# Expert gate-bias broadcast moved from a DMA to TensorE matmuls and ScalarE copies, with buffers and queues rearranged around it

A Trainium2 kernel in raw Bass, reviewed for correctness before it was run.

## The reference

~~~python
import numpy as np
import jax
import jax.numpy as jnp
def _softmax(x, axis=-1):
    return jax.nn.softmax(x, axis=axis)
def _gelu(x):
    return jax.nn.gelu(x, approximate=True)
def _silu(x):
    return jax.nn.silu(x)
def _sigmoid(x):
    return jax.nn.sigmoid(x)
def _layernorm(x, axis=-1, eps=1e-05):
    m = jnp.mean(x, axis=axis, keepdims=True)
    v = jnp.var(x, axis=axis, keepdims=True)
    return (x - m) / jnp.sqrt(v + eps)
def _scatter_add(tgt, idx, src, axis=0):
    return tgt.at[idx].add(src)
def _segment_sum(src, seg, n):
    return jax.ops.segment_sum(src, seg, n)
kernel_name = 'mk_metaformer_d1_conv_nhwc1024_r4_d81d26'
def setup_inputs(seed: int=0):
    np.random.seed(seed)
    _w = jnp.asarray
    def _rec_inputs():
        import jax
        import jax.numpy as jnp
        _gk = jax.random.key(seed)
        x = -0.000125 + 0.9999 * jax.random.normal(jax.random.fold_in(_gk, 1), (1, 64, 32, 256), jnp.float32)
        return x
    x = _rec_inputs()
    def _L0_conv_setup():
        import jax, jax.numpy as jnp
        import numpy as np
        H = 8
        EPS = 1e-05
        def _ln(x, g, b):
            m = jnp.mean(x, axis=-1, keepdims=True)
            v = jnp.mean((x - m) ** 2, axis=-1, keepdims=True)
            return (x - m) * jax.lax.rsqrt(v + EPS) * g + b
        key = jax.random.key(seed)
        B, d_m, n, L, p_d = (1, 64, 32, 256, 32)
        ks = jax.random.split(key, 12)
        s = 0.02
        return {'msa': jax.random.normal(ks[0], (B, d_m, n, L), jnp.float32), 'pairs': jax.random.normal(ks[1], (B, n, n, p_d), jnp.float32), 'ln_m_g': jnp.ones((d_m,), jnp.float32), 'ln_m_b': jnp.zeros((d_m,), jnp.float32), 'ln_p_g': jnp.ones((p_d,), jnp.float32), 'ln_p_b': jnp.zeros((p_d,), jnp.float32), 'Wq': jax.random.normal(ks[2], (d_m, d_m), jnp.float32) * s, 'Wk': jax.random.normal(ks[3], (d_m, d_m), jnp.float32) * s, 'Wv': jax.random.normal(ks[4], (d_m, d_m), jnp.float32) * s, 'Wg': jax.random.normal(ks[5], (d_m, d_m), jnp.float32) * s, 'bg': jnp.zeros((d_m,), jnp.float32), 'Wb': jax.random.normal(ks[6], (p_d, H), jnp.float32) * s, 'Wo': jax.random.normal(ks[7], (d_m, d_m), jnp.float32) * s, 'bo': jnp.zeros((d_m,), jnp.float32)}
    _L0_conv_all = _L0_conv_setup()
    _L0_conv_in = {k: v for k, v in _L0_conv_all.items() if k in ('pairs', 'ln_m_g', 'ln_m_b', 'ln_p_g', 'ln_p_b', 'Wq', 'Wk', 'Wv', 'Wg', 'bg', 'Wb', 'Wo', 'bo')}
    del _L0_conv_all
    def _L0_ffn_setup():
        import jax, jax.numpy as jnp
        import numpy as np
        TOP_K = 2
        key = jax.random.key(seed)
        ks = jax.random.split(key, 8)
        B, S, D, I, E = (4, 512, 256, 512, 8)
        scale = 0.02
        return {'hidden_states': jax.random.normal(ks[0], (B, S, D), dtype=jnp.float32), 'router_w': jax.random.normal(ks[1], (D, E), dtype=jnp.float32) * scale, 'router_b': jnp.zeros((E,), dtype=jnp.float32), 'gate_w': jax.random.normal(ks[2], (E, D, I), dtype=jnp.float32) * scale, 'gate_b': jnp.zeros((E, I), dtype=jnp.float32), 'up_w': jax.random.normal(ks[3], (E, D, I), dtype=jnp.float32) * scale, 'up_b': jnp.zeros((E, I), dtype=jnp.float32), 'down_w': jax.random.normal(ks[4], (E, I, D), dtype=jnp.float32) * scale, 'down_b': jnp.zeros((E, D), dtype=jnp.float32)}
    _L0_ffn_all = _L0_ffn_setup()
    _L0_ffn_in = {k: v for k, v in _L0_ffn_all.items() if k in ('router_w', 'router_b', 'gate_w', 'gate_b', 'up_w', 'up_b', 'down_w', 'down_b')}
    del _L0_ffn_all
    return {'x': x, 'L0_conv_pairs': _L0_conv_in['pairs'], 'L0_conv_ln_m_g': _L0_conv_in['ln_m_g'], 'L0_conv_ln_m_b': _L0_conv_in['ln_m_b'], 'L0_conv_ln_p_g': _L0_conv_in['ln_p_g'], 'L0_conv_ln_p_b': _L0_conv_in['ln_p_b'], 'L0_conv_Wq': _L0_conv_in['Wq'], 'L0_conv_Wk': _L0_conv_in['Wk'], 'L0_conv_Wv': _L0_conv_in['Wv'], 'L0_conv_Wg': _L0_conv_in['Wg'], 'L0_conv_bg': _L0_conv_in['bg'], 'L0_conv_Wb': _L0_conv_in['Wb'], 'L0_conv_Wo': _L0_conv_in['Wo'], 'L0_conv_bo': _L0_conv_in['bo'], 'L0_ffn_router_w': _L0_ffn_in['router_w'], 'L0_ffn_router_b': _L0_ffn_in['router_b'], 'L0_ffn_gate_w': _L0_ffn_in['gate_w'], 'L0_ffn_gate_b': _L0_ffn_in['gate_b'], 'L0_ffn_up_w': _L0_ffn_in['up_w'], 'L0_ffn_up_b': _L0_ffn_in['up_b'], 'L0_ffn_down_w': _L0_ffn_in['down_w'], 'L0_ffn_down_b': _L0_ffn_in['down_b']}
def reference(x, L0_conv_pairs, L0_conv_ln_m_g, L0_conv_ln_m_b, L0_conv_ln_p_g, L0_conv_ln_p_b, L0_conv_Wq, L0_conv_Wk, L0_conv_Wv, L0_conv_Wg, L0_conv_bg, L0_conv_Wb, L0_conv_Wo, L0_conv_bo, L0_ffn_router_w, L0_ffn_router_b, L0_ffn_gate_w, L0_ffn_gate_b, L0_ffn_up_w, L0_ffn_up_b, L0_ffn_down_w, L0_ffn_down_b):
    import jax
    import jax.numpy as jnp
    def _L0_conv_ref(msa, pairs, ln_m_g, ln_m_b, ln_p_g, ln_p_b, Wq, Wk, Wv, Wg, bg, Wb, Wo, bo):
        import jax, jax.numpy as jnp
        import numpy as np
        H = 8
        EPS = 1e-05
        def _ln(x, g, b):
            m = jnp.mean(x, axis=-1, keepdims=True)
            v = jnp.mean((x - m) ** 2, axis=-1, keepdims=True)
            return (x - m) * jax.lax.rsqrt(v + EPS) * g + b
        B, d_m, n, L = msa.shape
        dh = d_m // H
        sqrt_c = jnp.sqrt(jnp.asarray(dh, msa.dtype))
        x = _ln(jnp.transpose(msa, (0, 3, 2, 1)), ln_m_g, ln_m_b)
        p = _ln(pairs, ln_p_g, ln_p_b)
        bias = jnp.transpose(jnp.einsum('bijc,ch->bijh', p, Wb), (0, 3, 1, 2))[:, None]
        def heads(y):
            return jnp.transpose(y.reshape(B, L, n, H, dh), (0, 1, 3, 2, 4))
        q = heads(x @ Wq)
        k = heads(x @ Wk)
        v = heads(x @ Wv)
        g = jax.nn.sigmoid(heads(x @ Wg + bg))
        scores = jnp.einsum('blhnd,blhmd->blhnm', q, k) / sqrt_c + bias
        w = jax.nn.softmax(scores, axis=-1)
        attn = g * jnp.einsum('blhnm,blhmd->blhnd', w, v)
        attn = jnp.transpose(attn, (0, 1, 3, 2, 4)).reshape(B, L, n, d_m)
        out = attn @ Wo + bo
        return jnp.transpose(out, (0, 3, 2, 1))
    def _L0_ffn_ref(hidden_states, router_w, router_b, gate_w, gate_b, up_w, up_b, down_w, down_b):
        import jax, jax.numpy as jnp
        import numpy as np
        TOP_K = 2
        B, S, D = hidden_states.shape
        E = router_w.shape[1]
        x = hidden_states.reshape(-1, D)
        T = x.shape[0]
        logits = x @ router_w + router_b
        probs = jax.nn.softmax(logits, axis=-1)
        top_v, top_i = jax.lax.top_k(probs, TOP_K)
        top_v = top_v / jnp.sum(top_v, axis=-1, keepdims=True)
        weights = jnp.zeros((T, E), dtype=x.dtype).at[jnp.arange(T)[:, None], top_i].set(top_v)
        gate = jnp.einsum('td,edi->eti', x, gate_w) + gate_b[:, None, :]
        up = jnp.einsum('td,edi->eti', x, up_w) + up_b[:, None, :]
        h = jax.nn.silu(gate) * up
        expert_out = jnp.einsum('eti,eid->etd', h, down_w) + down_b[:, None, :]
        y = jnp.einsum('te,etd->td', weights, expert_out)
        return y.reshape(B, S, D)
    def _gn(v, G=32, eps=1e-05):
        B_, H_, W_, C_ = v.shape
        g = v.reshape(B_, H_, W_, G, C_ // G)
        m = jnp.mean(g, axis=(1, 2, 4), keepdims=True)
        s = jnp.var(g, axis=(1, 2, 4), keepdims=True)
        return ((g - m) / jnp.sqrt(s + eps)).reshape(v.shape)
    def _ln_c(v, eps=1e-06):
        m = jnp.mean(v, axis=-1, keepdims=True)
        s = jnp.var(v, axis=-1, keepdims=True)
        return (v - m) / jnp.sqrt(s + eps)
    def _ln_t(v, eps=1e-05):
        m = jnp.mean(v, axis=-1, keepdims=True)
        s = jnp.var(v, axis=-1, keepdims=True)
        return (v - m) / jnp.sqrt(s + eps)
    def _to_tokens(v):
        B_, H_, W_, C_ = v.shape
        return v.reshape(B_, H_ * W_, C_)
    def _from_tokens(t, like):
        return t.reshape(like.shape)
    x = x + _L0_conv_ref(_ln_c(x), L0_conv_pairs, L0_conv_ln_m_g, L0_conv_ln_m_b, L0_conv_ln_p_g, L0_conv_ln_p_b, L0_conv_Wq, L0_conv_Wk, L0_conv_Wv, L0_conv_Wg, L0_conv_bg, L0_conv_Wb, L0_conv_Wo, L0_conv_bo)
    t = _to_tokens(x)
    t = t + _L0_ffn_ref(_ln_t(t), L0_ffn_router_w, L0_ffn_router_b, L0_ffn_gate_w, L0_ffn_gate_b, L0_ffn_up_w, L0_ffn_up_b, L0_ffn_down_w, L0_ffn_down_b)
    x = _from_tokens(t, x)
    return x
_drawn_inputs = setup_inputs
def setup_inputs(seed=0):
    import zlib
    import numpy as np
    out = dict(_drawn_inputs(seed))
    spreads = {'L0_conv_ln_m_g': (1.0, 0.6),
     'L0_conv_ln_m_b': (0.0, 0.8),
     'L0_conv_ln_p_g': (1.0, 0.6),
     'L0_conv_ln_p_b': (0.0, 0.8),
     'L0_conv_bg': (0.0, 0.8),
     'L0_conv_bo': (0.0, 0.1),
     'L0_ffn_router_b': (0.0, 0.1),
     'L0_ffn_gate_b': (0.0, 0.8),
     'L0_ffn_up_b': (0.0, 0.8),
     'L0_ffn_down_b': (0.0, 0.1)}
    factors = {'L0_conv_pairs': 8.0,
     'L0_conv_Wq': 8.0,
     'L0_conv_Wk': 8.0,
     'L0_conv_Wv': 8.0,
     'L0_conv_Wg': 8.0,
     'L0_conv_Wb': 8.0,
     'L0_conv_Wo': 8.0,
     'L0_ffn_gate_w': 3.21,
     'L0_ffn_up_w': 3.181,
     'L0_ffn_down_w': 3.036}
    for name, (base, spread) in spreads.items():
        noise = np.random.default_rng([zlib.crc32(name.encode()), seed]).standard_normal(out[name].shape)
        drawn = base * np.exp(spread * noise) if base else spread * noise
        out[name] = jnp.asarray(drawn.astype(out[name].dtype))
    for name, factor in factors.items():
        out[name] = (out[name] * factor).astype(out[name].dtype)
    return out
~~~

## The kernel before

This version passed the check below.

Parts that the change does not touch are left out, as marked.

~~~python
import concourse.bass as bass
from concourse import mybir
from contextlib import ExitStack
D_MODEL = 64
N_SEQ = 32
L_COL = 256
HEADS = 8
D_HEAD = D_MODEL // HEADS
P_DIM = 32
EXPERTS = 8
FF = 512
P = 128
N_HALF = N_SEQ // 2
QUADS = N_HALF // 4
L_HALF = L_COL // 2
GROUP = 4
CHUNK = 16
PAIR = 2 * CHUNK
PAIRS = L_COL // PAIR
TOK = CHUNK * N_SEQ
VCOL = D_HEAD + 1
Q_SCALE = float(D_HEAD) ** -0.5
TOKENS = D_MODEL * N_SEQ
TILES = TOKENS // P
TOP_K = 2
SLOTS = P
BLOCKS = (TOKENS * TOP_K + EXPERTS * (SLOTS - 1)) // SLOTS
BODY = (BLOCKS - 3) // 4
W_EXP = 2 * 2 * FF + (FF // P) * L_COL
W_PIECE = W_EXP // 3
ASSIGN = TILES * TOP_K
PIECES = 4
PIECE = ASSIGN // PIECES
ROW = L_COL + EXPERTS
EPS_COL = 1e-6
EPS_TOK = 1e-5
def build(nc, x, pairs, ln_m_g, ln_m_b, ln_p_g, ln_p_b, Wq, Wk, Wv, Wg, bg, Wb, Wo, bo,
          router_w, router_b, gate_w, gate_b, up_w, up_b, down_w, down_b, out):
    fp32, fp16, i32 = mybir.dt.float32, mybir.dt.float16, mybir.dt.int32
    ALU, ACT, AX = mybir.AluOpType, mybir.ActivationFunctionType, mybir.AxisListType
    ctx = ExitStack()
    with ctx:
        def sb(name, shape, dt=fp32):
            return ctx.enter_context(nc.sbuf_tensor(name, shape, dt))
        def sem(name):
            return ctx.enter_context(nc.semaphore(name))
        x_rows = sb("x_rows", [P, N_HALF, L_COL])
        z_stack = sb("z_stack", [P, L_COL, N_SEQ], fp16)
        w_exp = sb("w_exp", [P, EXPERTS * 2 * W_EXP], fp16)
        w_stage = sb("w_stage", [P, 3, W_PIECE])
        kq = sb("kq", [P, GROUP * TOK + 2 * TOK])
        z_two = sb("z_two", [P, 2, PAIR * N_SEQ], fp16)
        s_exp = sb("s_exp", [P, 2, 2, TOK])
        e_t = sb("e_t", [P, 2, 2, TOK])
        v_t = sb("v_t", [P, 2, 8 * HEADS * GROUP * VCOL])
        gate = sb("gate", [P, 2, 2 * 4 * D_MODEL])
        g_pre = sb("g_pre", [P, 2 * 4 * D_MODEL])
        att_n = sb("att_n", [P, 4, 2, D_MODEL])
        att_t = sb("att_t", [P, TOK])
        v_flat = v_t[:].rearrange("p a b -> p (a b)")
        proj, att = (kq[:, (GROUP + i) * TOK:(GROUP + i + 1) * TOK] for i in range(2))
        q_hi, q_lo, k_hi, k_lo = (z_two[:, i, TOK * k:TOK * (k + 1)] for i in range(2) for k in range(2))
        ident = sb("ident", [P, P])
        ident_h = sb("ident_h", [P, P], fp16)
        ones_h = sb("ones_h", [P, P], fp16)
        w_hi = sb("w_hi", [P, 4 * D_MODEL], fp16)
        w_lo = sb("w_lo", [P, 4 * D_MODEL], fp16)
        bias_t = sb("bias_t", [64, 2 * P], fp16)
        pick = sb("pick", [64, P], fp16)
        head_mask = sb("head_mask", [P, GROUP])
        kb_head = sb("kb_head", [P, GROUP])
        small = sb("small", [P, 218])
        tok_s = sb("tok_s", [P, 2, 4, 32])
        pair_c = sb("pair_c", [P, 64])
        small_i = sb("small_i", [P, 2], i32)
        maxes = sb("maxes", [P, 2, 2 * CHUNK])
        rden = sb("rden", [P, 2, 32])
        wo_half2 = sb("wo_half2", [P, 2, D_MODEL])
        center = gate[:, 1, 0:P]
        before = k_lo[:, 384:512]
        banks = ctx.enter_context(nc.psum_tensor("bank", [P, 8, 512], fp32))
        bank = [banks[:, i, :] for i in range(8)]
        order = (0, 2, 1, 3)
        stages = [(h, q) for h in range(2) for q in order]
        stacked = [bank[k] for k in range(QUADS)] + [bank[6 + k % 2] for k in range(QUADS)]
        et_flat = e_t[:].rearrange("p a b c -> p (a b c)")
        se_flat = s_exp[:].rearrange("p a b c -> p (a b c)")
        k_exp = kq[:, 0:GROUP * TOK].rearrange("p (h t) -> p h t", h=GROUP)
        q_sb = [kq[:, GROUP * TOK + TOK * i:GROUP * TOK + TOK * (i + 1)] for i in range(2)]
        z_pair = [z_two[:, i, :] for i in range(2)]
        qe_words = kq[:, 0:GROUP * TOK]
        ve_flat = v_flat[:, 8 * TOK:]
# ... lines 93 to 97 left out
        x_col = [[t[:, n, :] for n in range(4)] for t in x_col]
        x_col.append([t[:, L_COL * n:L_COL * (n + 1)] for t in (gate[:, 0, :], att_t) for n in range(2)])
        squares = [se_flat[:, TOK * k:TOK * (k + 1)] for k in range(QUADS)]
        z_tok = [kq[:, TOK * k:TOK * (k + 1)] for k in range(QUADS)]\
            + [et_flat[:, TOK * k:TOK * (k + 1)] for k in range(QUADS)]
        z_parts = [spare[0][:, TOK * k:TOK * (k + 1)] for k in range(6)]\
            + [z_words[:, TOK * k:TOK * (k + 1)] for k in range(2)]
        z_parts = [z.bitcast(fp16).rearrange("p (t s d) -> p t s d", t=8, s=2) for z in z_parts]
        w_raw = par_flat[:, 0:256]
        w_fold = par_flat[:, 256:512]
        pr = [spare[1][:, 256 * i:256 * (i + 1)].rearrange("p (i c) -> p i c", c=P_DIM) for i in range(2)]
        pair_g, pair_b = pair_c[:, 0:1], pair_c[:, 1:2]
        wb_sb = pair_c[:, 2:10]
        pair_mv = pair_c[:, 16:32].rearrange("p (j s) -> p j s", s=2)
        pair_sd, pair_r, pair_t = (pair_c[:, 32 + 8 * i:40 + 8 * i] for i in range(3))
        eps_col, eps_tok = pair_c[:, 12:13], pair_c[:, 13:14]
        bn_pair = g_pre[:, 320:368].rearrange("p (j s) -> p j s", s=6)
        bn = g_pre[:, 0:96].rearrange("p (n s) -> p n s", s=6)
        bn2 = g_pre[:, 128:320].rearrange("p (n s) -> p n s", s=12)
        mv = small[:, 0:32].rearrange("p (n s) -> p n s", s=2)
        neg_mean = g_pre[:, 96:112]
        g_col, b_col, bo_col, bg_col, qb_col, kb_col, vb_col, gb_col = (small[:, 144 + i:145 + i] for i in range(8))
        v_tile = [v_t[:, i, :].rearrange("p (t h b c) -> p t h b c", t=8, h=HEADS, b=GROUP) for i in range(2)]
        N_TABLES = 13
        N_CONST, N_PAR, N_CENTER, N_ONES, N_PREP = 10, 18, 7, 2 + 2 * 4, 1 + 1 + 1 + 1 + 2
        var_col, sd_col, rs_col, tmp_col = (small[:, 32 + 16 * i:48 + 16 * i] for i in range(4))
        sd_tok = small[:, 96:112]
        sum_tok, sd_all, rs_tok, tmp_tok = ([tok_s[:, h, i, :] for h in range(2)] for i in range(4))
        rw_sb = small[:, 192:208].rearrange("p (c e) -> p c e", c=2)
        rb_row = small[:, 208:216]
        spare_row = small[:, 216:217]
        minus_mean = gate[:, 1, P:2 * P]
        wo_half = g_pre[:, 128:192]
        z_flat = z_stack[:].rearrange("p l n -> p (l n)")
        z_stack_v = z_stack[:].rearrange("p (a l) (h n) -> p a l h n", a=2, h=2)
        xn = z_stack[:].rearrange("p l n -> p (l n)").bitcast(fp32).rearrange("p (n l) -> p n l", n=N_HALF)
        gate_b_all = x_rows[:].rearrange("p n l -> p (n l)")
        up_b_all = v_flat[:, 0:EXPERTS * FF]
        down_b_all = et_flat
        x_t = [[half[:, TOK * k:TOK * k + TOK] for k in range(4)] for half in (qe_words, se_flat)]
        ws_flat = w_stage[:].rearrange("p k w -> p (k w)")
        def two(flat, at, size, dt=None, parts=None):
# ... lines 140 to 144 left out
            return out2
        xg = two(ws_flat, 0, ROW)
        x_hi = two(ve_flat, 0, P, fp16, 2)
        x_lo = two(ve_flat, 256, P, fp16, 2)
        y_sum = two(ws_flat, 1024, L_COL)
        yw = two(ws_flat, 1536, L_COL)
        h_sb = two(ws_flat, 2048, FF)
        g_sum = two(se_flat, 0, FF)
        g_silu = two(se_flat, 1024, FF)
        u_sum = [proj, att]
        h_hi = two(qe_words, 0, FF // 2, fp16, 4)
        h_lo = two(qe_words, 512, FF // 2, fp16, 4)
        r_place = se_flat.bitcast(fp16).rearrange("p (c t a) -> p c t a", c=PIECES, a=PIECE)
        r_values = gate[:].rearrange("p a b -> p (a b)")[:, 400:].bitcast(fp16).rearrange("p (t a) -> p t a", a=ASSIGN)
        r_dense, r_share = (ws_flat[:, 2048 + 128 * i:2048 + 128 * (i + 1)].rearrange("p (n e) -> p n e", n=TILES)
                            for i in range(2))
        r_iota128 = att_t[:, 0:128].bitcast(i32)
# ... lines 162 to 200 left out
                count[0] += 1
                eng.wait_ge(signal, count[0])
                return count[0]
            return step
        names = """
            const_p const_v z_in0 z_in1 dve_step x_in0 x_in1 x_in2 x_in3 par_in pairs_in pair_par_in r_in
            w_in0 w_in1 w_in2 w_prep ones_ready pair_v pool_pair root_out table_loaded
            stats_ready mean_ready negm_ready xcol_dve xcol_act cen_ready sq_ready sum_ready pair_stats
            ztok_ready zhi_ready zlo_pool zlo_dve ztr_ready zst_act zst_dve
            pe_prep pe_bias vec_copied bias_high bias_copied
            q_ps k_ps v_ps g_ps s_ps av_ps at_ps wo_ps
            q_ready k_ready max_ready sub_ready exp_ready et_ready v_ready
            rden_ready norm_ready gate_ready gate_one gated_ready x1_ready w_hi_done w_hi_pool w_lo_done
            rw_ready rt_ps rt_sb logit_ps lt_ready lt_ps rs_ready xn_act xn_pool rows_out x1_out
            route_p sel_ready route_ps shift_ready prob_ready den_ready wfirst_ready w_ready
            dense_out values_ready place_ready tab_ps gather_ready tables_ready bias_rows up_rows zero_ready pad_out
            x_got0 x_got1 share_ready xt_ps xh_ready xl_ready gu_ps gadd_ready silu_ready uadd_ready
            h_ready ht_ps hh_ready hl_ready y_ps yadd_ready y_ready y_landed0 y_landed1 landed_ready""".split()
        s = {n: sem(n) for n in names}
        token_rows = nc.dram_tensor("token_rows", (TOKENS, ROW), fp32, kind="Internal").ap()
        r_view = token_rows.rearrange("(d h n) l -> h d n l", h=2, n=N_HALF)
        block = ctx.enter_context(nc.Block())
        x_view = x[0].rearrange("d (h n) l -> h d n l", h=2)
        @block.sync
        def _(sp):
            for q in range(QUADS):
                for h in range(2):
                    sp.dma_start(x_rows[64 * h:64 * h + 64, 4 * q:4 * q + 4, :],
                                 x_view[h, :, 4 * q:4 * q + 4, :]).then_inc(s[f"x_in{q}"], 16)
            for h in range(2):
                rows = slice(64 * h, 64 * h + 64)
                for k, w in enumerate((Wq, Wk, Wv, Wg)):
                    sp.dma_start(w_raw[rows, 64 * k:64 * k + 64], w).then_inc(s["par_in"], 16)
                for col, v in ((g_col, ln_m_g), (b_col, ln_m_b), (bo_col, bo), (bg_col, bg)):
                    sp.dma_start(col[rows, :], v.rearrange("(d a) -> d a", a=1)).then_inc(s["par_in"], 16)
                sp.dma_start(wo_half[rows, :], Wo).then_inc(s["par_in"], 16)
            sp.dma_start(rw_sb, router_w.rearrange("(c p) e -> p c e", p=P)).then_inc(s["r_in"], 16)
            sp.dma_start(rb_row, router_b.partition_broadcast(P)).then_inc(s["r_in"], 16)
            def load_weights(e):
                parts = (gate_w[e].rearrange("(c p) i -> p c i", p=P), up_w[e].rearrange("(c p) i -> p c i", p=P),
                         down_w[e].rearrange("(c p) l -> p c l", p=P))
                for k in range(3):
                    if e >= 1:
                        if k < 2:
                            sp.wait_ge(s["w_hi_done"], 2 * (e - 1) + k + 1)
                        sp.wait_ge(s["w_lo_done"], 3 * (e - 1) + k + 1)
                    c = 2 if k < 2 else 4
                    sp.dma_start(w_stage[:, k, :].rearrange("p (c i) -> p c i", c=c),
                                 parts[k]).then_inc(s[f"w_in{k}"], 16)
            def copy_tokens(j):
                if j == 4:
                    sp.wait_ge(s["zst_dve"], 3)
                    sp.wait_ge(s["zst_act"], QUADS + 1)
                if j >= 4:
# ... lines 255 to 266 left out
            o_view = out[0:TOKENS, :].rearrange("(d h n) l -> h d n l", h=2, n=N_HALF)
            up_rows = up_b.rearrange("e i -> (e i)")
            for part in range(2):
                if part == 1:
                    sp.wait_ge(s["av_ps"], 2 * PAIRS)
                    for k in range(2):
                        half = slice(EXPERTS * FF // 2 * k, EXPERTS * FF // 2 * (k + 1))
                        sp.dma_start(up_b_all[:, half], up_rows[half].partition_broadcast(P)).then_inc(s["up_rows"], 16)
                sp.wait_ge(s["x1_ready"], 1 + PAIRS // 2 * (part + 1))
                cols = slice(L_HALF * part, L_HALF * (part + 1))
                for h in range(2):
                    sp.dma_start(o_view[h, :, :, cols], x_rows[64 * h:64 * h + 64, :, cols])\
                        .then_inc(s["x1_out"], 16)
            sp.wait_ge(s["zero_ready"], 1)
            sp.dma_start(out[TOKENS:TOKENS + SLOTS, :], ws_flat[:, 0:L_COL]).then_inc(s["pad_out"], 16)
            sp.dma_start(down_b_all, down_b.rearrange("e l -> (e l)").partition_broadcast(P)).then_inc(s["bias_rows"], 16)
            for part in range(2):
                if part == 0:
                    sp.wait_ge(s["xn_act"], TILES // 2)
                else:
                    sp.wait_ge(s["xn_act"], TILES - 4)
                    sp.wait_ge(s["xn_pool"], 4)
                tiles = slice(TILES // 2 * part, TILES // 2 * (part + 1))
                for h in range(2):
                    sp.dma_start(r_view[h, :, tiles, 0:L_COL], xn[64 * h:64 * h + 64, tiles, :])\
                        .then_inc(s["rows_out"], 16)
            sp.wait_ge(s["x1_out"], 64)
            sp.wait_ge(s["rt_ps"], 2 * (TILES // 4))
            sp.dma_start(gate_b_all, gate_b.rearrange("e i -> (e i)").partition_broadcast(P)).then_inc(s["bias_rows"], 16)
            sp.wait_ge(s["x1_out"], 64)
            sp.wait_ge(s["pad_out"], 16)
            for i in range(2):
                sp.wait_ge(s[f"y_landed{i}"], 16 * ((BLOCKS + 1 - i) // 2))
        @block.gpsimd
        def _(pool):
            const = steps(pool, s["const_p"])
            def eye(t):
                const(pool.memset(t, 0.0))
                const(pool.affine_select(out=t, in_=t, compare_op=ALU.not_equal, fill=1.0, base=0,
                                         pattern=[[-1, t.shape[1]]], channel_multiplier=1))
            eye(ident[:])
            eye(ident_h[:])
            for h in range(2):
                rows = pick[32 * h:32 * h + 32, :].rearrange("p (u n) -> p u n", u=4)
# ... lines 311 to 314 left out
            const(pool.iota(small_i[:, 0:1], pattern=[[0, 1]], base=0, channel_multiplier=1))
            mean_b = pair_mv[:, :, 0:1].broadcast_to([P, 8, P_DIM])
            rstd_b = pair_r.unsqueeze(2).broadcast_to([P, 8, P_DIM])
            pair = steps(pool, s["pool_pair"])
            pool.wait_ge(s["pair_stats"], 16)
# ... lines 320 to 398 left out
            for n in range(TILES - 4, TILES):
                pool.tensor_scalar(xn[:, n, :], x_rows[:, n, :], mv[:, n, 0:1], rs_col[:, n:n + 1],
                                   ALU.subtract, ALU.mult).then_inc(s["xn_pool"], 1)
            pool.wait_ge(s["prob_ready"], 1)
            pool.tensor_scalar(r_den, r_exp, 1.0, None, ALU.add).then_inc(s["den_ready"], 1)
# ... lines 404 to 412 left out
            pool.wait_ge(s["rows_out"], 64)
            pool.wait_ge(s["dense_out"], 32)
            pool.wait_ge(s["x1_out"], 64)
            pool.wait_ge(s["pad_out"], 16)
            pool.wait_ge(s["gather_ready"], 1)
            def gather(b):
                if b >= 2:
# ... lines 420 to 442 left out
        def _(pe):
            def keep_warm(count, free_bank=bank[7]):
                for _ in range(count):
                    pe.matmul(free_bank[:], ident_h[:], ones_h[:].unsqueeze(1).broadcast_to([P, 4, P]),
# ... lines 447 to 601 left out
            project(0, z, first=True)
            keep_warm(12, bank[3])
            scores(0, 0, first=True)
            pe.wait_ge(s["ztok_ready"], 2 * QUADS)
            values(0, z)
            gates(0, z)
            for k in range(QUADS, 2 * QUADS):
                stack_tokens(k)
            pe_step(0, 0, first=True)
            with pe.Fori(0, PAIRS // 2 - 1) as i:
                pe_step(2 * i + 1, 1)
                pe_step(2 * i + 2, 0)
            def router_tokens(c, k):
                if c == 1:
                    pe.wait_ge(s["rt_sb"], k + 1)
                for t in range(4):
                    mm = pe.transpose(bank[k][:, P * t:P * t + P], x_rows[:, 4 * k + t, P * c:P * c + P], ident[:])
                mm.then_inc(s["rt_ps"], 1)
            def router_logits(c, k):
                pe.wait_ge(s["rt_sb"], 4 * c + k + 1)
                mm = pe.matmul(bank[4][32 * k:32 * k + 32, :], rw_pad[:, c, :], x_t[c][k], start=(c == 0),
                               stop=(c == 1), skip_group_check=True)
                if c == 1 and k == 3:
                    mm.then_inc(s["logit_ps"], 1)
# ... lines 626 to 639 left out
            router_logits(0, 3)
            keep_warm(4, bank[5])
            project_out(PAIRS - 1)
            keep_warm(4, bank[5])
            pe.wait_ge(s["x1_ready"], 1 + PAIRS)
            router_tokens(1, 0)
            router_tokens(1, 1)
            router_logits(1, 0)
            router_tokens(1, 2)
            router_logits(1, 1)
            router_tokens(1, 3)
            router_logits(1, 2)
            router_logits(1, 3)
            pe.wait_ge(s["lt_ready"], 1)
            for k in range(4):
                mm = pe.transpose(bank[6][:, P * k:P * k + P], logit_t[:, P * k:P * k + P], ident[:])
            mm.then_inc(s["lt_ps"], 1)
            pe.wait_ge(s["sel_ready"], 1)
            pe.matmul(bank[3][:, 128:136], ones_h[:], r_incl[:, TILES - 1:EXPERTS * TILES:TILES], start=True, stop=True)
            pe.matmul(bank[3][:, 0:128], before, r_sel, start=True, stop=False, skip_group_check=True)
            pe.matmul(bank[3][:, 0:128], ones_h[:], r_incl, start=False, stop=True, skip_group_check=True)\
                .then_inc(s["route_ps"], 1)
            pe.wait_ge(s["wfirst_ready"], 1)
            keep_warm(8)
            pe.wait_ge(s["values_ready"], 1)
            for a in range(ASSIGN):
                if a % PIECE == 0:
                    pe.wait_ge(s["place_ready"], a // PIECE + 1)
                mm = pe.matmul(bank[4][:, 0:BLOCKS], r_place[:, a // PIECE, :, a % PIECE], r_values[:, :, a], start=(a == 0),
                               stop=(a == ASSIGN - 1))
            mm.then_inc(s["tab_ps"], 1)
            keep_warm(21)
            GU = [[bank[0], bank[1]], [bank[2], bank[3]]]
            XT, HT, YB = bank[4], bank[5], bank[6]
            expert_reg = [pe.alloc_register(f"pe_expert{i}") for i in range(2)]
            def load_expert(b, par):
                pe.reg_load(expert_reg[par], t_expert[0:1, bass.ds(b, 1)])
            def weights_of(par):
                return pe.snap(expert_reg[par], min_val=0, max_val=EXPERTS - 1) * (2 * W_EXP)
            def tokens_in(turn, par, first=False):
                b = 2 * turn + par
                pe.wait_ge(s[f"x_got{par}"], 16 * (turn + 1))
                if not first:
                    pe.wait_ge(s["xl_ready"], b)
                for c in range(2):
                    mm = pe.transpose(XT[:, P * c:P * c + P], xg[par][:, P * c:P * c + P], ident[:])
                mm.then_inc(s["xt_ps"], 1)
            def hidden(b, par, k, e, first=False):
# ... lines 688 to 692 left out
                for xs, w in ((x_hi, 0), (x_hi, 1), (x_lo, 0)):
                    for c in range(2):
                        mm = pe.matmul(GU[par][k][:], xs[par][:, c, :],
                                       w_exp[:, w * W_EXP + k * W_PIECE + c * FF:][:, bass.ds(e, FF)],
                                       start=(n == 0), stop=(n == 5))
                        n += 1
                mm.then_inc(s["gu_ps"], 1)
            def hidden_turned(b, par, first=False):
# ... lines 701 to 703 left out
                for c in range(4):
                    mm = pe.transpose(HT[:, P * c:P * c + P], h_sb[par][:, P * c:P * c + P], ident[:])
                mm.then_inc(s["ht_ps"], 1)
            def down(b, par, e, first=False):
# ... lines 708 to 711 left out
                for hs, w in ((h_hi, 0), (h_hi, 1), (h_lo, 0)):
                    if hs is h_lo:
                        pe.wait_ge(s["hl_ready"], b + 1)
                    for c in range(4):
                        mm = pe.matmul(YB[:, 0:L_COL], hs[par][:, c, :],
                                       w_exp[:, w * W_EXP + 2 * W_PIECE + c * L_COL:][:, bass.ds(e, L_COL)],
                                       start=(n == 0), stop=(n == 11))
                        n += 1
                mm.then_inc(s["y_ps"], 1)
            def pe_block(turn, par, first=False, more=2):
                b = 2 * turn + par
                if more >= 1:
                    e1 = weights_of(1 - par)
                    hidden(b + 1, 1 - par, 0, e1, first=first)
                hidden_turned(b, par, first=first)
                if more >= 1:
                    hidden(b + 1, 1 - par, 1, e1, first=first)
                e0 = weights_of(par)
                if more >= 2:
                    load_expert(b + 2, par)
                    tokens_in(turn + 1, par)
                down(b, par, e0, first=first)
            pe.wait_ge(s["tables_ready"], 1)
            load_expert(0, 0)
            load_expert(1, 1)
            tokens_in(0, 0, first=True)
            keep_warm(4)
            e0 = weights_of(0)
            hidden(0, 0, 0, e0, first=True)
            tokens_in(0, 1)
            hidden(0, 0, 1, e0, first=True)
            pe_block(0, 0, first=True)
            with pe.Fori(0, BODY) as i:
                pe_block(2 * i, 1)
                pe_block(2 * i + 1, 0)
                pe_block(2 * i + 1, 1)
                pe_block(2 * i + 2, 0)
            pe_block(2 * BODY, 1, more=1)
            pe_block(2 * BODY + 1, 0, more=0)
        @block.scalar
        def _(act):
            for i in range(4):
                rows = slice(32 * i, 32 * i + 32)
# ... lines 755 to 777 left out
            def high_parts(k):
                act.wait_ge(s["ztok_ready"], k + 1)
                act.activation(z_parts[k][:, :, 0, :], z_tok[k].rearrange("p (t d) -> p t d", t=8),
                               ACT.Copy).then_inc(s["zhi_ready"], 1)
            def stack_out(k):
                h, q = stages[k]
                act.wait_ge(s["ztr_ready"], k + 1)
                act.activation(z_stack_v[:, h, :, :, 4 * q:4 * q + 4],
                               stacked[k].bitcast(fp16).rearrange("p (i h l) -> p l h i", i=4, h=2),
                               ACT.Copy).then_inc(s["zst_act"], 1)
            def bias_high():
                act.wait_ge(s["pe_bias"], 1)
                bias_v = bias_t[0:32, :].rearrange("p (h i) -> p h i", i=N_SEQ)
                for i in range(4):
                    rows, cols = slice(32 * i, 32 * i + 32), slice(8 * i, 8 * i + 8)
                    act.activation(bias_v[:, :, cols], bank[6][rows, 0:64].rearrange("p (h i) -> p h i", i=8),
                                   ACT.Copy).then_inc(s["bias_high"], 1)
            bias_high()
            for k in range(QUADS):
# ... lines 797 to 804 left out
            def values_out(j):
# ... lines 806 to 810 left out
                for u in range(GROUP):
                    rows = slice(32 * u, 32 * u + 32)
                    act.activation(v_tile[j % 2][rows, :, :, u, 0:D_HEAD],
                                   bank[4][rows, :].rearrange("p (t h c) -> p t h c", t=8, h=HEADS),
                                   ACT.Copy).then_inc(s["v_ready"], 1)
            def gate_tanh(j):
                act.wait_ge(s["g_ps"], j + 1)
# ... lines 818 to 839 left out
            def weights_high(e, k):
                act.wait_ge(s[f"w_in{k}"], 16 * (e + 1))
                act.activation(w_exp[:, bass.ds(e * 2 * W_EXP + k * W_PIECE, W_PIECE)], w_stage[:, k, :],
                               ACT.Copy).then_inc(s["w_hi_done"], 1)
            def act_step(j):
                more = j + 1 < PAIRS
# ... lines 846 to 868 left out
            def tokens_out(c, k):
                act.wait_ge(s["rt_ps"], 4 * c + k + 1)
                act.activation(x_t[c][k], bank[k][:], ACT.Copy).then_inc(s["rt_sb"], 1)
            tokens_out(0, 0)
            tokens_out(0, 1)
# ... lines 874 to 878 left out
            act.activation(sd_tok[:, 1:2], eps_tok, ACT.Sqrt).then_inc(s["table_loaded"], 1)
            tokens_out(1, 0)
            tokens_out(1, 1)
            tokens_out(1, 2)
            tokens_out(1, 3)
            act.wait_ge(s["mean_ready"], 2 * TILES)
            act.activation(sd_col, mv[:, :, 1], ACT.Sqrt, bias=eps_tok).then_inc(s["root_out"], 1)
            act.wait_ge(s["logit_ps"], 1)
            act.activation(logit_t, bank[4][:], ACT.Copy).then_inc(s["lt_ready"], 1)
            act.wait_ge(s["rs_ready"], 1)
            for n in range(TILES - 4):
                normalised(n)
            act.wait_ge(s["shift_ready"], 1)
            act.activation(r_exp, r_exp, ACT.Exp).then_inc(s["prob_ready"], 1)
            act.activation(sd_tok[:, 1:2], eps_tok, ACT.Silu).then_inc(s["table_loaded"], 1)
            act.wait_ge(s["w_ready"], 4)
            for h in range(2):
                act.dma_start(r_view[h, :, :, L_COL:ROW], r_dense[64 * h:64 * h + 64, :, :]).then_inc(s["dense_out"], 16)
            act.wait_ge(s["tables_ready"], 1)
            def tokens_high(b, par, first=False):
                act.wait_ge(s["xt_ps"], b + 1)
                if not first:
                    act.wait_ge(s["gu_ps"], 2 * (b - 1))
                act.activation(x_hi[par], bank[4][:, 0:L_COL].rearrange("p (c t) -> p c t", c=2),
                               ACT.Copy).then_inc(s["xh_ready"], 1)
            def share_of(b):
                e = act.value_load(t_expert[0:1, b:b + 1], min_val=0, max_val=EXPERTS - 1)
                act.activation(t_weight[:, b:b + 1], xg[b % 2][:, L_COL:][:, bass.ds(e, 1)], ACT.Copy)\
                    .then_inc(s["share_ready"], 1)
            def silu(b, par, first=False):
                act.wait_ge(s["gadd_ready"], b + 1)
                if not first:
                    act.wait_ge(s["h_ready"], b - 1)
                act.activation(g_silu[par], g_sum[par], ACT.Silu).then_inc(s["silu_ready"], 1)
            def hidden_high(b, par, first=False):
                act.wait_ge(s["ht_ps"], b + 1)
                act.activation(h_hi[par], bank[5][:].rearrange("p (c t) -> p c t", c=4),
                               ACT.Copy).then_inc(s["hh_ready"], 1)
            def weigh(b, par, first=False):
                act.wait_ge(s["yadd_ready"], b + 1)
                act.wait_ge(s["share_ready"], b + 1)
                if b >= 2:
                    act.wait_ge(s[f"y_landed{b % 2}"], 16 * (b // 2))
                act.activation(yw[par], y_sum[par], ACT.Copy, scale=t_weight[:, bass.ds(b, 1)])\
                    .then_inc(s["y_ready"], 1)
            def act_block(b, par, first=False, more=2):
# ... lines 925 to 930 left out
                weigh(b, par, first=first)
            tokens_high(0, 0, first=True)
            share_of(0)
            tokens_high(1, 1, first=True)
            share_of(1)
            silu(0, 0, first=True)
            act_block(0, 0, first=True)
            for b in range(1, BLOCKS - 2):
                act_block(b, b % 2)
# ... lines 940 to 942 left out
        def _(dve):
# ... lines 944 to 1196 left out
            dve.tensor_tensor(values, values, tid_h.unsqueeze(1).unsqueeze(1).broadcast_to(by_token), ALU.mult)\
                .then_inc(s["values_ready"], 1)
            for c in range(PIECES):
                dve.tensor_tensor(r_place[:, c], r_count,
                                  r_p[:, PIECE * c:PIECE * (c + 1)].unsqueeze(1).broadcast_to([P, P, PIECE]),
                                  ALU.is_equal).then_inc(s["place_ready"], 1)
            dve.wait_ge(s["tab_ps"], 1)
            tok = bank[4][:, 0:BLOCKS]
            empty = r_tab[:, 128:128 + BLOCKS]
            dve.tensor_scalar(t_gather, tok, -1.0, 0.0, ALU.add, ALU.max).then_inc(s["gather_ready"], 1)
            step(dve.tensor_scalar(empty, tok, 0.0, spare_row, ALU.is_equal, ALU.mult))
            step(dve.scalar_tensor_tensor(out=t_scatter, in0=empty, scalar=-1.0, in1=tok, op0=ALU.add, op1=ALU.add))
# ... lines 1209 to 1211 left out
            dve.tensor_scalar(t_expert, r_tab[:, 0:BLOCKS], EXPERTS - 1.0, None, ALU.min)\
                .then_inc(s["tables_ready"], 1)
            dve.wait_ge(s["tables_ready"], 1)
            before_e, past = r_tab[:, 40:40 + BLOCKS], r_tab[:, 80:80 + BLOCKS]
            halves, ints = [r_tab[:, 168 + 40 * i:168 + 40 * i + BLOCKS] for i in range(2)], r_ints[:, 128:128 + BLOCKS]
            step(dve.tensor_tensor(r_ecmp, r_ecmp, r_nb.unsqueeze(1).broadcast_to([P, BLOCKS, EXPERTS]), ALU.mult))
            step(dve.tensor_reduce(before_e, r_ecmp, AX.X, ALU.add))
            step(dve.tensor_scalar(past, iota_f[:, 0:BLOCKS], r_cum[:, EXPERTS - 1:EXPERTS], 0.0, ALU.subtract, ALU.max))
# ... lines 1220 to 1225 left out
            def tokens_low(b, par, first=False):
                dve.wait_ge(s["xh_ready"], b + 1)
                dve.tensor_tensor(x_lo[par], bank[4][:, 0:L_COL].rearrange("p (c t) -> p c t", c=2), x_hi[par],
                                  ALU.subtract).then_inc(s["xl_ready"], 1)
            def expert_of(b):
                return dve.value_load(t_expert[0:1, bass.ds(b, 1)], min_val=0, max_val=EXPERTS - 1)
            def gate_bias(b, par, e, first=False):
                dve.wait_ge(s["gu_ps"], 2 * b + 1)
                if not first:
                    dve.wait_ge(s["silu_ready"], b - 1)
                dve.tensor_tensor(g_sum[par], bank[2 * par][:], gate_b_all[:, bass.ds(e * FF, FF)], ALU.add)\
                    .then_inc(s["gadd_ready"], 1)
            def up_bias(b, par, e, first=False):
                dve.wait_ge(s["gu_ps"], 2 * b + 2)
                dve.tensor_tensor(u_sum[par], bank[2 * par + 1][:], up_b_all[:, bass.ds(e * FF, FF)], ALU.add)\
                    .then_inc(s["uadd_ready"], 1)
            def gated(b, par, first=False):
# ... lines 1243 to 1251 left out
            def down_bias(b, par, e, first=False):
                dve.wait_ge(s["y_ps"], b + 1)
                dve.tensor_tensor(y_sum[par], bank[6][:, 0:L_COL], down_b_all[:, bass.ds(e * L_COL, L_COL)], ALU.add)\
                    .then_inc(s["yadd_ready"], 1)
            def dve_block(b, par, first=False, more=2):
                if more >= 1:
                    e1 = expert_of(b + 1)
                    gate_bias(b + 1, 1 - par, e1, first=first)
                hidden_low(b, par)
                if more >= 1:
                    up_bias(b + 1, 1 - par, e1)
                if more >= 2:
                    tokens_low(b + 2, par)
                if more >= 1:
                    gated(b + 1, 1 - par, first=first)
                down_bias(b, par, expert_of(b), first=first)
            tokens_low(0, 0)
            tokens_low(1, 1)
            e0 = expert_of(0)
            dve.wait_ge(s["bias_rows"], 32)
            gate_bias(0, 0, e0, first=True)
            dve.wait_ge(s["up_rows"], 32)
            up_bias(0, 0, e0)
            gated(0, 0, first=True)
            dve_block(0, 0, first=True)
            with dve.Fori(0, BODY) as i:
                for k in range(4):
                    dve_block(4 * i + k + 1, (k + 1) % 2)
            dve_block(BLOCKS - 2, 1, more=1)
            dve_block(BLOCKS - 1, 0, more=0)
_INS = ['x', 'L0_conv_pairs', 'L0_conv_ln_m_g', 'L0_conv_ln_m_b', 'L0_conv_ln_p_g', 'L0_conv_ln_p_b', 'L0_conv_Wq',
        'L0_conv_Wk', 'L0_conv_Wv', 'L0_conv_Wg', 'L0_conv_bg', 'L0_conv_Wb', 'L0_conv_Wo', 'L0_conv_bo',
        'L0_ffn_router_w', 'L0_ffn_router_b', 'L0_ffn_gate_w', 'L0_ffn_gate_b', 'L0_ffn_up_w', 'L0_ffn_up_b',
        'L0_ffn_down_w', 'L0_ffn_down_b']
def kernel(**inputs):
# ... lines 1287 to 1292 left out
    for name in _INS:
        a = _np.ascontiguousarray(inputs[name])
        arrays[f"in_{name}_dram"] = a
        args.append(nc.dram_tensor(f"in_{name}_dram", a.shape, _mybir.dt.from_np(a.dtype), kind="ExternalInput").ap())
    args.append(nc.dram_tensor("out_dram", (TOKENS + SLOTS, L_COL), _mybir.dt.float32, kind="ExternalOutput").ap())
    build(nc, *args)
    r = _run(nc, [arrays], core_ids=[0])
    return r.results[0]["out_dram"][:TOKENS].reshape(1, D_MODEL, N_SEQ, L_COL)
~~~

## The change

The gate bias of the eight experts must stand on all 128 partitions before the expert loop. Instead of a late 128-fold broadcast DMA, the kernel loads the eight rows early into `gate_rows`. TensorE replicates each row with a one-hot matmul while it would otherwise be warming up, and ScalarE copies the PSUM banks into `gate_b_all`. The share write to DRAM moves from ScalarE's queue to SP's, and `rden` moves into `tok_s` to free SBUF for the new rows.

~~~diff
--- before.py
+++ after.py
@@ -30,8 +30,9 @@
 W_PIECE = W_EXP // 3
 ASSIGN = TILES * TOP_K
 PIECES = 4
 PIECE = ASSIGN // PIECES
+GATE_BANK = (0, 1, 2, 5, 7, 6, 2, 3)
 ROW = L_COL + EXPERTS
 EPS_COL = 1e-6
 EPS_TOK = 1e-5
 def build(nc, x, pairs, ln_m_g, ln_m_b, ln_p_g, ln_p_b, Wq, Wk, Wv, Wg, bg, Wb, Wo, bo,
@@ -72,10 +73,10 @@
         small = sb("small", [P, 218])
         tok_s = sb("tok_s", [P, 2, 4, 32])
         pair_c = sb("pair_c", [P, 64])
         small_i = sb("small_i", [P, 2], i32)
+        gate_rows = sb("gate_rows", [EXPERTS, FF])
         maxes = sb("maxes", [P, 2, 2 * CHUNK])
-        rden = sb("rden", [P, 2, 32])
         wo_half2 = sb("wo_half2", [P, 2, D_MODEL])
         center = gate[:, 1, 0:P]
         before = k_lo[:, 384:512]
         banks = ctx.enter_context(nc.psum_tensor("bank", [P, 8, 512], fp32))
@@ -115,8 +116,9 @@
         bn = g_pre[:, 0:96].rearrange("p (n s) -> p n s", s=6)
         bn2 = g_pre[:, 128:320].rearrange("p (n s) -> p n s", s=12)
         mv = small[:, 0:32].rearrange("p (n s) -> p n s", s=2)
         neg_mean = g_pre[:, 96:112]
+        rden = tok_s[:, 0, 0:2, :]
         g_col, b_col, bo_col, bg_col, qb_col, kb_col, vb_col, gb_col = (small[:, 144 + i:145 + i] for i in range(8))
         v_tile = [v_t[:, i, :].rearrange("p (t h b c) -> p t h b c", t=8, h=HEADS, b=GROUP) for i in range(2)]
         N_TABLES = 13
         N_CONST, N_PAR, N_CENTER, N_ONES, N_PREP = 10, 18, 7, 2 + 2 * 4, 1 + 1 + 1 + 1 + 2
@@ -212,9 +214,9 @@
             q_ready k_ready max_ready sub_ready exp_ready et_ready v_ready
             rden_ready norm_ready gate_ready gate_one gated_ready x1_ready w_hi_done w_hi_pool w_lo_done
             rw_ready rt_ps rt_sb logit_ps lt_ready lt_ps rs_ready xn_act xn_pool rows_out x1_out
             route_p sel_ready route_ps shift_ready prob_ready den_ready wfirst_ready w_ready
-            dense_out values_ready place_ready tab_ps gather_ready tables_ready bias_rows up_rows zero_ready pad_out
+            dense_out values_ready place_ready tab_ps gather_ready tables_ready rows_in gb_ps gb_ready bias_rows up_rows zero_ready pad_out
             x_got0 x_got1 share_ready xt_ps xh_ready xl_ready gu_ps gadd_ready silu_ready uadd_ready
             h_ready ht_ps hh_ready hl_ready y_ps yadd_ready y_ready y_landed0 y_landed1 landed_ready""".split()
         s = {n: sem(n) for n in names}
         token_rows = nc.dram_tensor("token_rows", (TOKENS, ROW), fp32, kind="Internal").ap()
@@ -235,8 +237,9 @@
                     sp.dma_start(col[rows, :], v.rearrange("(d a) -> d a", a=1)).then_inc(s["par_in"], 16)
                 sp.dma_start(wo_half[rows, :], Wo).then_inc(s["par_in"], 16)
             sp.dma_start(rw_sb, router_w.rearrange("(c p) e -> p c e", p=P)).then_inc(s["r_in"], 16)
             sp.dma_start(rb_row, router_b.partition_broadcast(P)).then_inc(s["r_in"], 16)
+            sp.dma_start(gate_rows[:], gate_b).then_inc(s["rows_in"], 16)
             def load_weights(e):
                 parts = (gate_w[e].rearrange("(c p) i -> p c i", p=P), up_w[e].rearrange("(c p) i -> p c i", p=P),
                          down_w[e].rearrange("(c p) l -> p c l", p=P))
                 for k in range(3):
@@ -289,11 +292,11 @@
                 tiles = slice(TILES // 2 * part, TILES // 2 * (part + 1))
                 for h in range(2):
                     sp.dma_start(r_view[h, :, tiles, 0:L_COL], xn[64 * h:64 * h + 64, tiles, :])\
                         .then_inc(s["rows_out"], 16)
-            sp.wait_ge(s["x1_out"], 64)
-            sp.wait_ge(s["rt_ps"], 2 * (TILES // 4))
-            sp.dma_start(gate_b_all, gate_b.rearrange("e i -> (e i)").partition_broadcast(P)).then_inc(s["bias_rows"], 16)
+            sp.wait_ge(s["w_ready"], 4)
+            for h in range(2):
+                sp.dma_start(r_view[h, :, :, L_COL:ROW], r_dense[64 * h:64 * h + 64, :, :]).then_inc(s["dense_out"], 16)
             sp.wait_ge(s["x1_out"], 64)
             sp.wait_ge(s["pad_out"], 16)
             for i in range(2):
                 sp.wait_ge(s[f"y_landed{i}"], 16 * ((BLOCKS + 1 - i) // 2))
@@ -653,23 +656,33 @@
             pe.wait_ge(s["lt_ready"], 1)
             for k in range(4):
                 mm = pe.transpose(bank[6][:, P * k:P * k + P], logit_t[:, P * k:P * k + P], ident[:])
             mm.then_inc(s["lt_ps"], 1)
+            def gate_bias_rows(experts):
+                for e in experts:
+                    if e == 6:
+                        pe.wait_ge(s["gb_ready"], 3)
+                    pe.matmul(bank[GATE_BANK[e]], ident[0:EXPERTS, e:e + 1].broadcast_to([EXPERTS, P]), gate_rows[:],
+                              start=True, stop=True).then_inc(s["gb_ps"], 1)
+            pe.wait_ge(s["rows_in"], 16)
+            gate_bias_rows(range(3))
             pe.wait_ge(s["sel_ready"], 1)
             pe.matmul(bank[3][:, 128:136], ones_h[:], r_incl[:, TILES - 1:EXPERTS * TILES:TILES], start=True, stop=True)
             pe.matmul(bank[3][:, 0:128], before, r_sel, start=True, stop=False, skip_group_check=True)
             pe.matmul(bank[3][:, 0:128], ones_h[:], r_incl, start=False, stop=True, skip_group_check=True)\
                 .then_inc(s["route_ps"], 1)
+            gate_bias_rows(range(3, 6))
             pe.wait_ge(s["wfirst_ready"], 1)
-            keep_warm(8)
+            keep_warm(6)
             pe.wait_ge(s["values_ready"], 1)
             for a in range(ASSIGN):
                 if a % PIECE == 0:
                     pe.wait_ge(s["place_ready"], a // PIECE + 1)
                 mm = pe.matmul(bank[4][:, 0:BLOCKS], r_place[:, a // PIECE, :, a % PIECE], r_values[:, :, a], start=(a == 0),
                                stop=(a == ASSIGN - 1))
             mm.then_inc(s["tab_ps"], 1)
-            keep_warm(21)
+            gate_bias_rows(range(6, EXPERTS))
+            keep_warm(15)
             GU = [[bank[0], bank[1]], [bank[2], bank[3]]]
             XT, HT, YB = bank[4], bank[5], bank[6]
             expert_reg = [pe.alloc_register(f"pe_expert{i}") for i in range(2)]
             def load_expert(b, par):
@@ -735,8 +748,9 @@
             load_expert(0, 0)
             load_expert(1, 1)
             tokens_in(0, 0, first=True)
             keep_warm(4)
+            pe.wait_ge(s["gb_ready"], EXPERTS)
             e0 = weights_of(0)
             hidden(0, 0, 0, e0, first=True)
             tokens_in(0, 1)
             hidden(0, 0, 1, e0, first=True)
@@ -890,11 +904,13 @@
                 normalised(n)
             act.wait_ge(s["shift_ready"], 1)
             act.activation(r_exp, r_exp, ACT.Exp).then_inc(s["prob_ready"], 1)
             act.activation(sd_tok[:, 1:2], eps_tok, ACT.Silu).then_inc(s["table_loaded"], 1)
-            act.wait_ge(s["w_ready"], 4)
-            for h in range(2):
-                act.dma_start(r_view[h, :, :, L_COL:ROW], r_dense[64 * h:64 * h + 64, :, :]).then_inc(s["dense_out"], 16)
+            act.wait_ge(s["x1_out"], 64)
+            act.wait_ge(s["xn_pool"], 4)
+            for e in range(EXPERTS):
+                act.wait_ge(s["gb_ps"], e + 1)
+                act.activation(gate_b_all[:, FF * e:FF * (e + 1)], bank[GATE_BANK[e]], ACT.Copy).then_inc(s["gb_ready"], 1)
             act.wait_ge(s["tables_ready"], 1)
             def tokens_high(b, par, first=False):
                 act.wait_ge(s["xt_ps"], b + 1)
                 if not first:
@@ -1267,9 +1283,10 @@
                 down_bias(b, par, expert_of(b), first=first)
             tokens_low(0, 0)
             tokens_low(1, 1)
             e0 = expert_of(0)
-            dve.wait_ge(s["bias_rows"], 32)
+            dve.wait_ge(s["bias_rows"], 16)
+            dve.wait_ge(s["gb_ready"], EXPERTS)
             gate_bias(0, 0, e0, first=True)
             dve.wait_ge(s["up_rows"], 32)
             up_bias(0, 0, e0)
             gated(0, 0, first=True)
~~~

## The check

The check is the build for the chip, then a run in the instruction-level simulator with its race detector on. The run must end, and the outputs must be finite and agree with the reference within bounds. The ways it can end:

A. it passes
B. a data race: two accesses to the same memory (SBUF, PSUM or DRAM) that nothing orders, a PSUM bank conflict among them
C. a semaphore race: a wait that different increments can meet, or an increment or clear that is not ordered with a wait and can change what the wait sees
D. deadlock or hang: instructions wait on each other for ever, whether the build finds the cycle, the simulator stops, or the run times out
E. NaN or inf turns up in an output or on the way
F. wrong values: finite, but they differ from the reference by more than the check allows
G. a read of memory that was never written or still holds another tile's data, or an access out of bounds
H. the build refuses the kernel: no space, an operand or instruction that the hardware rules do not allow, or a check of the builder such as low-precision accumulation
I. the chip stops the program with an error

## The review, before the run

**PSUM banks of the broadcast (highest risk).** `GATE_BANK = (0, 1, 2, 5, 7, 6, 2, 3)` gives each expert a bank. Each must be free when TensorE writes it and untouched until ScalarE has copied it.

- Banks 0–2, experts 0–2: last used by `router_tokens(1, k)`. `router_logits(1, 3)` waits for `rt_sb` 8, so ScalarE has read them. Safe.
- Bank 5, expert 3: earlier warm-up writes come from the same engine, and the attention readers finish before `x1_ready`. Safe.
- Bank 6, expert 5: DVE reads the transposed logits there. TensorE has passed `sel_ready`. This is safe if DVE's hidden code takes the logits out before that point, which is likely because the router bias must be added.
- Bank 2 again, expert 6: `pe.wait_ge(s["gb_ready"], 3)` covers the copy of expert 2. Safe.
- Bank 3, expert 7: DVE's read of the route counts precedes `place_ready`, which TensorE has waited for. Safe.
- Bank 7, expert 4: not safe. The helper is `def keep_warm(count, free_bank=bank[7])`, and it writes a full 512-column matmul into that bank.

The order on TensorE is `gate_bias_rows(range(3, 6))`, a wait for `wfirst_ready`, then `keep_warm(6)` with the default bank. So the row of expert 4 is written to bank 7, and six dummy matmuls follow over the same bytes.

ScalarE reads bank 7 in `act.activation(gate_b_all[:, FF * e:FF * (e + 1)], bank[GATE_BANK[e]], ACT.Copy)` at e = 4, after `gb_ps` 5. For safety `keep_warm(6)` would have to wait for `gb_ready` 5.

All waits on this new semaphore are in the diff: 3 on TensorE before expert 6, `EXPERTS` on TensorE before `hidden(0, 0, 0, ...)`, and `EXPERTS` on DVE. None precedes `keep_warm(6)`. `wfirst_ready` cannot carry the order: nothing upstream of it waits for the copies. `keep_warm(15)` has only `gb_ready` 3 behind it, and `keep_warm(4)` also precedes the wait for 8.

A TensorE write and a ScalarE read of one bank are therefore unordered. The Trainium skill's page "PSUM — Partial Sum Buffer" says such a meeting in one bank and quadrant raises a collision error.

If the warm-up wins, bank 7 holds identity times ones, so expert 4's gate bias becomes 1.0 everywhere. ScalarE has a Silu table load, two waits and four copies before this one, so the overwrite is likely.

**Semaphore counts.**
- `gb_ps` and `gb_ready` each reach 8.
- `rows_in` reaches 16.
- `bias_rows` loses one DMA, and its wait drops from 32 to 16.
- `dense_out` still receives 32, now from SP.

**Deadlock.** ScalarE's copies 0–5 need early TensorE work (for 3–5 behind DVE's `sel_ready`) plus `x1_out` 64 and `xn_pool` 4. Experts 6 and 7 need DVE's placement, which does not wait for `gb_ready`. SP's `w_ready` wait follows the row DMAs. No cycle was found.

**`gate_b_all` over `x_rows`.** The copies wait for `x1_out` 64 and `xn_pool` 4. ScalarE has already passed `rt_ps` 8 and its own normalisation reads. Safe.

**`rden` over `tok_s[:, 0, 0:2, :]`.** It takes over the first half's sums and roots. These feed the token normalisation, which `ztok_ready` closes before attention normalises anything. Likely safe, though the code is hidden.

**SBUF space.** The visible allocations come to about 212,624 bytes per partition against about 212,800. It is tight but fits.

**Matmul shape and numerics.** K = 8, M = 128, N = 512 in fp32 fills one bank. The one-hot stationary operand has step 0, and `gate_rows` is fully loaded. The sum is a value plus zeros.

**Least trusted place:** bank 7 in `GATE_BANK` against `keep_warm`'s default bank.

Chances: A 5%, B 85%, C 1%, D 1%, E 1%, F 4%, G 1%, H 2%, I 0%.

Forecast: B.

## The result

The version failed with a data race.

~~~text
RaceCondition: Single-core race (core 0)
WRITE(x_rows) without proper synchronization with prior op READ(x_rows) which is Activation instruction #175, but this WRITE is only synchronized with Activation instructions through #174.
Prior Instruction I-3924 : ACT Activation wait:S[rs_ready]>=1 out=[dt.float32@z_stack_set:[[4096, 128], [1, 256]]] in=[dt.float32@x_rows_set:[[4096, 128], [1, 256]], dt.float32@g_pre_set+96:[[512, 128], [1, 1]], dt.float32@small_set+64:[[218, 128], [1, 1]], 0] func=ActivationFunctionType.Identity  update:S[xn_act]++1
Current Instruction I-3942 : ACT Activation wait:S[gb_ps]>=1 out=[dt.float32@x_rows_set:[[4096, 128], [1, 512]]] in=[dt.float32@bank_set:[[4096, 128], [1, 512]], 0, 1, 0] func=ActivationFunctionType.Copy  update:S[gb_ready]++1
~~~

## The repair

A later version passed the same check. Against the failing version:

~~~diff
--- before.py
+++ after.py
@@ -25,19 +25,19 @@
 TOP_K = 2
 SLOTS = P
 BLOCKS = (TOKENS * TOP_K + EXPERTS * (SLOTS - 1)) // SLOTS
 BODY = (BLOCKS - 3) // 4
 W_EXP = 2 * 2 * FF + (FF // P) * L_COL
 W_PIECE = W_EXP // 3
 ASSIGN = TILES * TOP_K
 PIECES = 4
 PIECE = ASSIGN // PIECES
-GATE_BANK = (0, 1, 2, 5, 7, 6, 2, 3)
+GATE_BANK = (0, 1, 2, 5, 6, 0, 1, 2)
 ROW = L_COL + EXPERTS
 EPS_COL = 1e-6
 EPS_TOK = 1e-5
 def build(nc, x, pairs, ln_m_g, ln_m_b, ln_p_g, ln_p_b, Wq, Wk, Wv, Wg, bg, Wb, Wo, bo,
           router_w, router_b, gate_w, gate_b, up_w, up_b, down_w, down_b, out):
     fp32, fp16, i32 = mybir.dt.float32, mybir.dt.float16, mybir.dt.int32
     ALU, ACT, AX = mybir.AluOpType, mybir.ActivationFunctionType, mybir.AxisListType
     ctx = ExitStack()
     with ctx:
@@ -653,20 +653,20 @@
             router_tokens(1, 3)
             router_logits(1, 2)
             router_logits(1, 3)
             pe.wait_ge(s["lt_ready"], 1)
             for k in range(4):
                 mm = pe.transpose(bank[6][:, P * k:P * k + P], logit_t[:, P * k:P * k + P], ident[:])
             mm.then_inc(s["lt_ps"], 1)
             def gate_bias_rows(experts):
                 for e in experts:
-                    if e == 6:
-                        pe.wait_ge(s["gb_ready"], 3)
+                    if e >= 5:
+                        pe.wait_ge(s["gb_ready"], e - 4)
                     pe.matmul(bank[GATE_BANK[e]], ident[0:EXPERTS, e:e + 1].broadcast_to([EXPERTS, P]), gate_rows[:],
                               start=True, stop=True).then_inc(s["gb_ps"], 1)
             pe.wait_ge(s["rows_in"], 16)
             gate_bias_rows(range(3))
             pe.wait_ge(s["sel_ready"], 1)
             pe.matmul(bank[3][:, 128:136], ones_h[:], r_incl[:, TILES - 1:EXPERTS * TILES:TILES], start=True, stop=True)
             pe.matmul(bank[3][:, 0:128], before, r_sel, start=True, stop=False, skip_group_check=True)
             pe.matmul(bank[3][:, 0:128], ones_h[:], r_incl, start=False, stop=True, skip_group_check=True)\
                 .then_inc(s["route_ps"], 1)
@@ -900,18 +900,19 @@
             act.wait_ge(s["logit_ps"], 1)
             act.activation(logit_t, bank[4][:], ACT.Copy).then_inc(s["lt_ready"], 1)
             act.wait_ge(s["rs_ready"], 1)
             for n in range(TILES - 4):
                 normalised(n)
             act.wait_ge(s["shift_ready"], 1)
             act.activation(r_exp, r_exp, ACT.Exp).then_inc(s["prob_ready"], 1)
             act.activation(sd_tok[:, 1:2], eps_tok, ACT.Silu).then_inc(s["table_loaded"], 1)
             act.wait_ge(s["x1_out"], 64)
+            act.wait_ge(s["xn_act"], TILES - 4)
             act.wait_ge(s["xn_pool"], 4)
             for e in range(EXPERTS):
                 act.wait_ge(s["gb_ps"], e + 1)
                 act.activation(gate_b_all[:, FF * e:FF * (e + 1)], bank[GATE_BANK[e]], ACT.Copy).then_inc(s["gb_ready"], 1)
             act.wait_ge(s["tables_ready"], 1)
             def tokens_high(b, par, first=False):
                 act.wait_ge(s["xt_ps"], b + 1)
                 if not first:
                     act.wait_ge(s["gu_ps"], 2 * (b - 1))
~~~

## Which parts matter

Each of these was run through the same check:

- only the part of the repair at lines 34 to 34 (from `GATE_BANK = (0, 1, 2, 5, 7, 6, 2, 3)`) of the failing version: failed with a data race ("PsumBankConflict: PSUM bank conflict (core 0): Activation READ(bank) and the earlier PE WRITE(bank) both use PSUM bank 0, partitions 0-31, and nothing orders them: the earlier instruction is PE instruction #1567 and engine Activation is only synchronized with PE instructions through #1559. Two engines may not access one 2048-byte PSUM bank within the same 32-partition quadrant at the same time, reads included and whether or not their bytes overlap (here partitions 0-127 on PE and 0-127 on Activation): the bank is one single-ported RAM per partition and t")
- only the part of the repair at lines 662 to 663 (from `if e == 6:`) of the failing version: failed with a data race, as before
- only the part of the repair at lines 909 to 909 (from `act.wait_ge(s["xn_pool"], 4)`) of the failing version: failed with a data race ("PsumBankConflict: PSUM bank conflict (core 0): Activation READ(bank) and the earlier PE WRITE(bank) both use PSUM bank 7, partitions 0-31, and nothing orders them: the earlier instruction is PE instruction #1573 and engine Activation is only synchronized with PE instructions through #1566. Two engines may not access one 2048-byte PSUM bank within the same 32-partition quadrant at the same time, reads included and whether or not their bytes overlap (here partitions 0-127 on PE and 0-127 on Activation): the bank is one single-ported RAM per partition and t")
- the repair without its part at lines 34 to 34 (from `GATE_BANK = (0, 1, 2, 5, 7, 6, 2, 3)`) of the failing version: failed with a data race ("PsumBankConflict: PSUM bank conflict (core 0): Activation READ(bank) and the earlier PE WRITE(bank) both use PSUM bank 7, partitions 0-31, and nothing orders them: the earlier instruction is PE instruction #1573 and engine Activation is only synchronized with PE instructions through #1566. Two engines may not access one 2048-byte PSUM bank within the same 32-partition quadrant at the same time, reads included and whether or not their bytes overlap (here partitions 0-127 on PE and 0-127 on Activation): the bank is one single-ported RAM per partition and t")
- the repair without its part at lines 662 to 663 (from `if e == 6:`) of the failing version: failed with a data race ("PsumBankConflict: PSUM bank conflict (core 0): Activation READ(bank) and the earlier PE WRITE(bank) both use PSUM bank 0, partitions 0-31, and nothing orders them: the earlier instruction is PE instruction #1567 and engine Activation is only synchronized with PE instructions through #1559. Two engines may not access one 2048-byte PSUM bank within the same 32-partition quadrant at the same time, reads included and whether or not their bytes overlap (here partitions 0-127 on PE and 0-127 on Activation): the bank is one single-ported RAM per partition and t")
- the repair without its part at lines 909 to 909 (from `act.wait_ge(s["xn_pool"], 4)`) of the failing version: failed with a data race, as before

## Why

**The reported fault.** `gate_b_all` is a view of `x_rows`. Both hold 4096 columns, so expert e's 512 columns lie over the 256-column rows n = 2e and 2e+1.

ScalarE normalises rows 0 to 11 (`for n in range(TILES - 4): normalised(n)`), and GPSIMD does rows 12 to 15. Experts 0 to 5 therefore overwrite rows that ScalarE itself reads. Experts 6 and 7 overwrite GPSIMD's rows.

The tool's prior instruction reads `x_rows_set` from column 0 for 256 columns, with `g_pre_set+96` and `small_set+64`. These are the first columns of `neg_mean` and `rs_col`, so it is row n = 0, and it increments `xn_act`. The current instruction writes 512 columns of `x_rows_set` from column 0 after `gb_ps` >= 1, so it is the copy for e = 0.

Between the normalising loop and the first copy, ScalarE waits for `shift_ready` 1, `x1_out` 64, `xn_pool` 4 and `gb_ps` 1. By the tool's message, none of them carries the completion of ScalarE's own normalising reads. TensorE had waited for `lt_ready` before the first bias matmul, so `gb_ps` proves the `logit_t` copy done. That copy stands just before the normalising loop, which fits "through #174" against read #175. Being later in ScalarE's program is not an ordering to the checker; a completion wait is.

The version before had that edge. The bias DMA sat on SP's queue behind `sp.wait_ge(s["xn_act"], TILES - 4)` and `sp.wait_ge(s["xn_pool"], 4)`. The change carried over only the second.

**A second fault behind it.** With only the `xn_act` wait added, the run fails on bank 7: TensorE #1573 writes, and ScalarE is ordered only through #1566. Counting one number per matmul, #1566 is e = 4, #1567 is e = 5, and `keep_warm(6)` is #1568 to #1573. `keep_warm` writes `bank[7]` by default, and `GATE_BANK[4]` is 7. No wait on `gb_ready` stands between them.

**The repair.**
- `act.wait_ge(s["xn_act"], TILES - 4)` removes the reported race. All 12 increments must arrive before the first copy, so it is a cure and does not merely silence the check. Without it the run fails as before.
- `GATE_BANK = (0, 1, 2, 5, 6, 0, 1, 2)` takes the bias rows out of bank 7. Without it the run fails on bank 7.
- `if e >= 5` with `gb_ready` >= `e - 4` is needed because the new tuple reuses banks 0, 1 and 2 for e = 5, 6 and 7. Those need copies 0, 1 and 2 done, which are counts 1, 2 and 3. Without it the run fails on bank 0: #1567 (e = 5) against #1559. Counting back over e = 4, e = 3, three route matmuls, e = 2 and e = 1, #1559 is e = 0.

Alone, the bank tuple fails on bank 0. Alone, the `gb_ready` lines fail as before. The repair touches none of the following: the move of the share DMA to SP, `rden` inside `tok_s`, the warm-up counts and `rows_in`. No run undoes any of them alone. The move of the share DMA also took `act.wait_ge(s["w_ready"], 4)` off ScalarE's queue ahead of the copies; whether that wait would have carried the order depends on hidden code and is not run.

**Not settled.** No run shows values, so whether expert 4's bias would really be overwritten is not run. Keeping bank 7 and giving `keep_warm` another bank or a wait for `gb_ready` 5 is also not run.

## On a chip

The reported race probably does no harm on a chip: the Trainium skill's page "TensorE: Matmul & The Clock Gate" calls ScalarE's queue strict FIFO, and in the code eleven more normalisations, an Exp and a Silu stand between the read of row 0 and the write, though nothing shown measures a write after a read on one ScalarE. The bank-7 fault behind it could do harm, since the skill's page "PSUM — Partial Sum Buffer" says a TensorE write meeting a ScalarE read in one bank and quadrant raises an error and returns wrong data. The code also lets the warm-up replace the row before it is copied.

## The review in hindsight

The letter was right, but the reported race was one the review had declared closed. The bank-7 conflict it forecast is real, as the run with only the `xn_act` wait shows, but it is the second fault.

The step that went wrong is: "ScalarE has already passed `rt_ps` 8 and its own normalisation reads. Safe." Having issued the reads was taken as having completed them. The review listed the copies' waits and never asked which of them proves `xn_act`.

The diff and the code around it would have shown it. The removed gate-bias DMA stood on SP's queue after `sp.wait_ge(s["xn_act"], TILES - 4)`, while the new ScalarE code waits only for `x1_out`, `xn_pool` and `gb_ps`. The copies for experts 0 to 5 write rows 0 to 11, which `range(TILES - 4)` assigns to ScalarE, so the missing half of the old pair of waits is visible without the hidden body of `normalised`.

The bank-7 argument was sound: it found the default `free_bank=bank[7]`, listed every `gb_ready` wait and showed that none precedes `keep_warm(6)`. Its remark that an overwrite is "likely" remains not run.

## What to carry to other kernels

When a write moves from one queue to another, list every wait the old queue had already passed, not just those next to the moved line, and find each one again on the new queue; list also the waits that the same change takes off the new queue. An engine whose compute instruction overwrites a buffer that its own earlier compute instructions read still needs a completion wait for those reads, or an explicit drain, under this checker; program order does not count. When a PSUM bank takes on a new use, look for helpers that write a default bank, and when a bank is used again, require the count that proves its last reader is done.
